# A change to a kernel

A Trainium2 kernel in raw Bass. Each change is traced through the code before it is run; then its result is given, and at the end why.

## The inputs

From the reference program:

~~~python
kernel_name = 'mk_flamingo_gated_d4_seqx_r4_ddd3a8'
~~~

The reference program's inputs, by name, type and shape:

~~~text
x: float32 [4, 512, 256]
ctx_512: float32 [4, 64, 128]
g_xattn: float32 [4]
g_ffn: float32 [4]
L0_xattn_Wk: float32 [256, 256]
L0_xattn_bk: float32 [256]
L0_xattn_Wq: float32 [256, 256]
L0_xattn_bq: float32 [256]
L0_xattn_Wv: float32 [256, 256]
L0_xattn_bv: float32 [256]
L0_xattn_Wck: float32 [128, 256]
L0_xattn_bck: float32 [256]
L0_xattn_Wcq: float32 [256, 256]
L0_xattn_bcq: float32 [256]
L0_xattn_Wcv: float32 [128, 256]
L0_xattn_bcv: float32 [256]
L0_xattn_Wp: float32 [256, 256]
L0_xattn_bp: float32 [256]
L0_ffn_W_fc: float32 [1024, 256]
L0_ffn_b_fc: float32 [1024]
L0_ffn_A_fc: float32 [16, 256]
L0_ffn_B_fc: float32 [1024, 16]
L0_ffn_W_proj: float32 [256, 1024]
L0_ffn_b_proj: float32 [256]
L0_ffn_A_proj: float32 [16, 1024]
L0_ffn_B_proj: float32 [256, 16]
L1_xattn_Wq: float32 [256, 256]
L1_xattn_Wkv: float32 [512, 128]
L1_xattn_Wo: float32 [256, 256]
L1_ffn_W_in: float32 [256, 1024]
L1_ffn_b_in: float32 [1024]
L1_ffn_W_out: float32 [1024, 256]
L1_ffn_b_out: float32 [256]
L2_xattn_Wq: float32 [256, 256]
L2_xattn_bq: float32 [256]
L2_xattn_Wk: float32 [128, 256]
L2_xattn_bk: float32 [256]
L2_xattn_Wv: float32 [128, 256]
L2_xattn_bv: float32 [256]
L2_ffn_w_g: float32 [256, 8]
L2_ffn_c_fc: float32 [8, 256, 1024]
L2_ffn_c_proj: float32 [8, 1024, 256]
L3_xattn_ln1_g: float32 [256]
L3_xattn_ln1_b: float32 [256]
L3_xattn_ln2_g: float32 [256]
L3_xattn_ln2_b: float32 [256]
L3_xattn_a1_wq: float32 [16, 256, 32]
L3_xattn_a1_wk: float32 [16, 256, 32]
L3_xattn_a1_wv: float32 [16, 256, 32]
L3_xattn_a1_li1_w: float32 [512, 256]
L3_xattn_a1_li1_b: float32 [256]
L3_xattn_a1_lnx_g: float32 [256]
L3_xattn_a1_lnx_b: float32 [256]
L3_xattn_a1_lny_g: float32 [256]
L3_xattn_a1_lny_b: float32 [256]
L3_xattn_a1_ln3_g: float32 [256]
L3_xattn_a1_ln3_b: float32 [256]
L3_xattn_a1_li2_w: float32 [256, 1024]
L3_xattn_a1_li2_b: float32 [1024]
L3_xattn_a1_li3_w: float32 [1024, 256]
L3_xattn_a1_li3_b: float32 [256]
L3_xattn_a2_wq: float32 [16, 256, 32]
L3_xattn_a2_wk: float32 [16, 128, 32]
L3_xattn_a2_wv: float32 [16, 128, 32]
L3_xattn_a2_li1_w: float32 [512, 256]
L3_xattn_a2_li1_b: float32 [256]
L3_xattn_a2_lnx_g: float32 [256]
L3_xattn_a2_lnx_b: float32 [256]
L3_xattn_a2_lny_g: float32 [128]
L3_xattn_a2_lny_b: float32 [128]
L3_xattn_a2_ln3_g: float32 [256]
L3_xattn_a2_ln3_b: float32 [256]
L3_xattn_a2_li2_w: float32 [256, 1024]
L3_xattn_a2_li2_b: float32 [1024]
L3_xattn_a2_li3_w: float32 [1024, 256]
L3_xattn_a2_li3_b: float32 [256]
L3_ffn_gate_w: float32 [16, 256]
L3_ffn_gate_bias: float32 [16]
L3_ffn_gate_proj: float32 [16, 352, 256]
L3_ffn_up_proj: float32 [16, 352, 256]
L3_ffn_down_proj: float32 [16, 256, 352]
L3_ffn_shared_gate_w: float32 [704, 256]
L3_ffn_shared_up_w: float32 [704, 256]
L3_ffn_shared_down_w: float32 [256, 704]
~~~

## The kernel

This version passes the check below. Parts that the changes do not touch are left out, as marked.

~~~python
import concourse.bass as bass
from concourse import mybir
from contextlib import ExitStack
F32 = mybir.dt.float32
U32 = mybir.dt.uint32
BF16 = mybir.dt.bfloat16
ALU = mybir.AluOpType
ACT = mybir.ActivationFunctionType
AX, AXY = mybir.AxisListType.X, mybir.AxisListType.XY
RMAX = bass.bass_isa.ReduceOp.max
P = 128
B, T, C = 4, 512, 256
QT = T // P
NT = B * QT
KC = C // P
TC, CC = 64, 128
H = 16
FF = 4 * C
FC = FF // P
# ... lines 20 to 24 left out
E2, CAP = 8, 640
# ... lines 26 to 28 left out
EPS = 1e-5
ROUND = 12582912.0
NEG = -1e30
PACKS = {
    "w0a": dict(wq=2 * 512, wk=2 * 512, wv=2 * 256, wcq=2 * 256, wck=256, wcv=256, wp=2 * 256,
                bq=4, bk=4, bcq=2, bck=2),
# ... lines 35 to 44 left out
ROWS = ["b0v", "b0cv", "b0p", "b0proj", "b1out", "b2v", "ln1g", "ln1b", "ln2g", "ln2b",
        "a1li1b", "a1li3b", "a2li1b", "a2li3b"]
NROWS = len(ROWS) * C + E3
# ... lines 48 to 55 left out
def width(pack):
    return sum(PACKS[pack].values())
def program(nc, x_in, ctxT_in, ctx_in, gates_in, packs_in, lora_in, rows_in, e2_in, e3_in,
            slots2, yslots2, slots3, yslots3, out):
    ctx = ExitStack()
    with ctx:
        def sems(stage, names):
            return dict(**{n: ctx.enter_context(nc.semaphore(f"{stage}_{n}")) for n in names.split()})
        LAY, at = {}, 0
# ... lines 65 to 71 stand in the diff
                   ("more", 1024)]
        for name, n in regions:
            LAY[name] = (at, n)
            at += n
        arena = ctx.enter_context(nc.sbuf_tensor("arena", [P, at], F32))
# ... lines 77 to 87 left out
        def region(name, off=0, n=None):
            a, size = LAY[name]
            n = size - off if n is None else n
            assert off + n <= at - a
            return arena[:, a + off:a + off + n]
        def view(name, pattern, start=0, cols=None, **k):
            return region(name, start, cols).rearrange(pattern, **k)
        PS = ctx.enter_context(nc.psum_tensor("PS", [P, 8, 512], F32))
        X = view("X", "p (t c) -> p t c", c=C)
        XN = view("V", "p (t c) -> p t c", 0, NT * C, c=C)
        XNT = view("V", "p (k n) -> p k n", 0, KC * NT * P, k=KC)
        ident = region("ident")
        ones = region("ones")
        small = region("small")
        tg = region("tgate")
        xn = view("xn", "p (t c) -> p t c", c=C)
        xT = view("xT", "p (k n) -> p k n", k=KC)
        xT2 = view("Pr", "p (k n) -> p k n", 2 * T, KC * T, k=KC)
        qT = view("qT", "p (k n) -> p k n", n=T)
        kT = view("kT", "p (k n) -> p k n", n=T)
        hT = arena[:, LAY["qT"][0]:LAY["qT"][0] + FC * T].rearrange("p (k n) -> p k n", n=T)
        PRB = [region("yT", i * 512, 512) for i in range(6)]
        BYLEN = {4: region("y", 0, 4 * 512), 3: region("PT", 0, 4 * 384), 2: region("more", 0, 4 * 256),
                 1: region("PT", 4 * 384, 4 * 128)}
        L3ROWS = 6 * C
        turned2 = region("rows", L3ROWS, 4 * 256)
        xn_of = [xn, view("rows", "p (t c) -> p t c", L3ROWS + 4 * C, QT * C, c=C)]
        row = {n: region("rows", i * C, C) for i, n in enumerate(ROWS)}
        gbias = region("rows", len(ROWS) * C, E3)
        def pack_views(names, start, name):
            off = start
            res = {}
            for pk in names:
                d = {}
                for k, n in PACKS[pk].items():
                    d[k] = region(name, off, n)
                    off += n
                res[pk] = dict(**d)
# ... lines 126 to 132 stand in the diff
        win = region("Pr", 0, 2 * FF)
        def kv_views(name, off, d):
            nch, heads = H * d // P, P // (2 * d)
            w = T + H * d
            both = region(name, off, B * w).rearrange("p (b w) -> p b w", b=B)
            kb = both[:, :, 0:T].rearrange("p b (c h n) -> p c b h n", c=nch, h=heads)
            vb = both[:, :, T:w].rearrange("p b (r e) -> p b r e", r=H // 2)
            return dict(k=kb, v=vb, d=d, nch=nch, heads=heads), off + B * w
# ... lines 141 to 143 left out
        def narrow(bank):
            half_ = B * TC
            return (lambda c: PS[:, bank, c * half_:(c + 1) * half_],
                    lambda b: PS[:, bank + 1 + b // 2, b % 2 * H * D0:(b % 2 + 1) * H * D0])
        for kv in (kv0, kv1):
# ... lines 149 to 158 left out
        ctxdup = region("ctx", 0, B * 2 * TC).rearrange("p (b j n) -> p b j n", b=B, j=2)
        ctxT = region("ctx", B * 2 * TC, B * TC)
        so = [0]
        def scratch(n):
            so[0] += n
            assert so[0] <= LAY["small"][1], so[0]
            return small[:, so[0] - n:so[0]]
        stats = scratch(QT * 6)
        mv = scratch(QT * 2)
        rstd = scratch(QT)
        varp = scratch(QT)
        nmax = scratch(64)
        rsum = scratch(64)
        rrec = scratch(64)
        amax = scratch(16)
        mhalf = scratch(4)
        em = scratch(2)
        parity = scratch(2)
        group16 = scratch(4)
        group32 = scratch(2)
        nothing = scratch(1)
        bqm = scratch(8)
        bk0 = scratch(2)
        carrier = scratch(1)
        cround = scratch(1)
        wcomb = scratch(NT * NX3)
# ... lines 185 to 190 stand in the diff
        xf = sems("features", "xn_ready xT_psum xT_act xT_dve")
        N_L01, N_D, N_E, N_F, N_CTX, N_G, N_H = 0, 12, 16, 20, 24, 25, 49
        J_D, J_E, J_F, J_G, J_H = 12, 16, 20, 24, 40
        class Chain:
            def __init__(self, eng, sem, base=0, it=None, per=0):
                self.eng, self.sem, self.base, self.it, self.per, self.n = eng, sem, base, it, per, 0
            def value(self, n):
                return self.base + (n if self.it is None else self.it * self.per + n)
            def mark(self, ins):
                ins.then_inc(self.sem, 1)
                self.n += 1
                return self.n
            def wait(self, n):
                self.eng.wait_ge(self.sem, self.value(n))
            def link(self, ins):
                self.wait(self.mark(ins))
            def close(self):
                assert self.it is None or self.n == self.per, f"{self.sem}: {self.n} steps, {self.per} said"
            def after(self, iterations=1):
                return self.base + self.n * iterations
        def dve_stats(src, tiles):
            nc.vector.memset(carrier, 0.0)
            for t in tiles:
                last = nc.vector.bn_stats(stats[:, 6 * t:6 * t + 6], src(t))
            return last
        def dve_norm(ch, it, src, dst, n=QT, first=0):
            v = nc.vector
            ch.link(dve_stats(src, range(first, n)))
            v.memset(carrier, 0.0)
            for t in range(n):
                last = v.bn_aggr(mv[:, 2 * t:2 * t + 2], stats[:, 6 * t:6 * t + 6])
            ch.link(last)
            v.tensor_scalar(varp[:, 0:n], mv3[:, 0:n, 1], EPS, None, ALU.add).then_inc(norm["var"], 1)
            v.wait_ge(norm["rstd"], it + 1)
            for t in range(n):
                last = v.tensor_scalar(dst(t), src(t), mv[:, 2 * t:2 * t + 1], rstd[:, t:t + 1],
                                       ALU.subtract, ALU.mult)
            return last
        def pool_norm(pool, it, n=QT):
            pool.wait_ge(norm["var"], it + 1)
            nc.gpsimd.tensor_tensor(rstd[:, 0:n], varp[:, 0:n], mhalf[:, 0:n], ALU.pow).then_inc(norm["rstd"], 1)
        def dve_moments(ch, j, src):
            ch.link(dve_stats(src, range(QT)))
            if j:
                nc.vector.wait_ge(xf["xn_ready"], j)
# ... lines 236 to 239 left out
            nc.vector.tensor_scalar(varp, mv3[:, :, 1], EPS, None, ALU.add).then_inc(norm["var"], 1)
        def pool_normed(pool, j, src, dst):
            pool_norm(pool, j)
            pool.wait_ge(norm["rstd"], j + 1)
# ... lines 244 to 247 left out
        def pe_to_features(src, nchunk, bank0):
            last = []
            for c in range(nchunk):
                for t in range(QT):
                    ins = nc.tensor.transpose(PS[:, bank0 + c, t * P:(t + 1) * P],
                                              src[:, t, c * P:(c + 1) * P], ident)
                last.append(ins)
            return last
        def pe_turn_x(pe, j, src, bank=6):
# ... lines 257 to 259 left out
        def pe_x_here(pe, j):
            pe.wait_ge(xf["xT_act"], j + 1)
            pe.wait_ge(xf["xT_dve"], j + 1)
        def pe_features(pe, j):
            pe_turn_x(pe, j, xn)
            pe_x_here(pe, j)
# ... lines 266 to 272 left out
        def act_context_values(act, s, kv):
            for b in range(B):
                act.wait_ge(s["kv_psum"], kv["v_here"](b))
                src = kv["v_at"](b).rearrange("p (r j e) -> p r j e", j=2, e=kv["d"])
                vb = kv["v"][:, b].rearrange("p r (j e) -> p r j e", j=2)
# ... lines 278 to 280 left out
        def dve_context(v, s, kv, bk, bv, tmp, ch, values=True):
            for c in range(kv["nch"]):
                v.wait_ge(s["kv_psum"], kv["k_here"](c))
                src = kv["k_at"](c).rearrange("p (b n) -> p b n", b=B)
# ... lines 285 to 291 left out
            for b in range(B if values else 0):
                v.wait_ge(s["kv_psum"], kv["v_here"](b))
                src = kv["v_at"](b)
                if bv is not None:
                    t = tmp[:, b * H * kv["d"]:(b + 1) * H * kv["d"]]
                    ch.link(nc.vector.tensor_tensor(t, src, bv, ALU.add))
                    src = t
                vb = kv["v"][:, b].rearrange("p r (j e) -> p r j e", j=2)
# ... lines 300 to 315 left out
        def turned(kt, causal):
            lo, hi = span(kt, causal)
            n = (hi - lo) // P
            home = turned2 if n == 2 and causal else BYLEN[n]
            return home.rearrange("p (h q) -> p h q", h=4)
# ... lines 321 to 324 left out
        def head_of(cfg, g, hh):
            c, turn = chunk_of(cfg, g)
            strip = (0, 2, 1, 3)[hh]
            rows = slice(64 * (strip // 2), 64 * (strip // 2) + 64)
# ... lines 329 to 394 left out
                        ins = nc.tensor.matmul(PS[:, cfg["bank"]["v"] + i % 2, 0:nv], cfg["xkv"][:, k, c * P:(c + 1) * P],
                                               cfg["wv"][:, k * nv:(k + 1) * nv], start=k == 0, stop=k == KC - 1)
# ... lines 397 to 399 left out
                        ins = nc.tensor.matmul(PS[:, cfg["bank"][what] + i % 2, :], w, src[:, k, :], start=k == 0, stop=k == KC - 1)
# ... lines 401 to 442 left out
            def scores(n, hhs):
                g, t = steps[n]
                w = widths(t, cfg["causal"])[1]
                for hh in hhs:
                    if n >= 1:
                        pe.wait_ge(s["probs"], tally(cfg, it, "probs", (n - 1) * 4 + hh + 1))
                    q, k, _ = head_of(cfg, g, hh)
                    ins = nc.tensor.matmul(PS[:, hh, 0:w], q[:, t * P:(t + 1) * P], k[:, 0:w],
                                           start=True, stop=not cfg["causal"])
                    if not cfg["causal"]:
                        ins.then_inc(s["scores"], 1)
                if cfg["causal"]:
                    for hh in hhs:
                        nc.tensor.matmul(PS[:, hh, t * P:w], ident16[:, :], causal16[:, :], start=False, stop=True
                                         ).then_inc(s["scores"], 1)
# ... lines 458 to 535 left out
        def dve_self(v, s, it, cfg, ch, between=None):
# ... lines 537 to 585 left out
                        nc.vector.tensor_copy(cfg["shares"].rearrange("p (n e) -> p n e", e=cfg["d"]),
                                              share.unsqueeze(2).to_broadcast([P, T // cfg["d"], cfg["d"]])
                                              ).then_inc(s["rrec"], 1)
# ... lines 589 to 610 left out
                    ins = nc.tensor.matmul(PS[:, cfg["bank"] + c, :], cfg["wq"][:, k * H * d + c * P:k * H * d + (c + 1) * P],
                                           xT[:, k, :], start=k == 0, stop=k == KC - 1)
# ... lines 613 to 731 left out
            nc.vector.tensor_reduce(rsum[:, folded:], region("Pr", last, 1024).rearrange("p (h n) -> p h n", n=TC),
                                    AX, ALU.add)
# ... lines 734 to 767 left out
        def dve_join(v, s, it, b, gate, ch, biased=None):
# ... lines 769 to 777 left out
        def dve_residual(v, s, it, b, bank0, gate, bias, ch, src=None):
# ... lines 779 to 832 left out
        def plain_copy_act():
            nc.scalar.activation(xT[:, 0, :], PS[:, 6, :], ACT.Copy).then_inc(xf["xT_act"], 1)
        def plain_copy_dve():
            nc.vector.tensor_copy(xT[:, 1, :], PS[:, 7, :]).then_inc(xf["xT_dve"], 1)
        def XT(j):
            return j * KC + KC
# ... lines 839 to 858 left out
            nc.tensor.matmul(PS[:, 3, 0:8], region("shift"), b0qk, start=True, stop=True).then_inc(cst["shifted"], 1)
# ... lines 860 to 862 left out
            nc.vector.tensor_scalar(bqm[:, 0:4:2], w0["bq"][:, 0:4:2], D0 ** -0.5, None, ALU.mult)
            nc.vector.tensor_scalar(bqm[:, 1:4:2], bqm[:, 4:6], D0 ** -0.5, None, ALU.mult)
            nc.vector.tensor_tensor(bk0, w0["bk"][:, 0:4:2], bqm[:, 6:8], ALU.add).then_inc(cst["masks"], 1)
# ... lines 866 to 877 left out
        odd3 = arena[:, LAY["kv"][0] + o3:LAY["kv"][0] + o3 + 4 * T].rearrange("p (c n) -> p c n", c=4)
# ... lines 879 to 884 left out
        def v0_on_dve(t, bank):
            of = PS[:, bank, 0:C].rearrange("p (h x e) -> p h x e", x=2, e=D0)
            bias = row["b0v"].rearrange("p (h x e) -> p h x e", x=2, e=D0)
# ... lines 888 to 919 left out
        dve_step = sems("dve", "step")["step"]
        done = sems("done", "stages")["stages"]
        STAGE = {n: i + 1 for i, n in enumerate("l01 l1ffn l2a route2 l2moe l3a route3".split())}
        sd = sems("l1ffn", "win_psum win_act win_dve amax amax_all scale xq_act xq h_psum h hq_act hq out_psum "
                           "used")
# ... lines 925 to 999 left out
        def dve_scale(v, i, ch):
# ... lines 1001 to 1005 left out
            nc.vector.reciprocal(ax[:, c + 3:c + 4], ax[:, c + 2:c + 3]).then_inc(sd["scale"], 1)
        def dve_l1ffn(v, base):
            s = sd
            v.memset(scratch(1), 0.0).then_inc(s["h"], 4)
# ... lines 1010 to 1012 left out
            with v.Fori(0, B) as b:
                ch = Chain(v, dve_step, base, b, 3)
                dve_norm(ch, N_D + b, lambda t: X[:, bass.ds(b * QT + t, 1), :].rearrange("p a c -> p (a c)"),
                         lambda t: xn[:, t, :]).then_inc(xf["xn_ready"], 1)
                v.wait_ge(xf["xn_ready"], b + (J_D + 1))
                ch.link(nc.vector.tensor_reduce(ax[:, bass.ds(b, 1)], xn, AXY, ALU.max, apply_absolute_value=True))
                v.wait_ge(xf["xT_psum"], XT(b + J_D))
                nc.vector.tensor_copy(XNT[:, 1, rows_of(b)], PS[:, 7, :]).then_inc(xf["xT_dve"], 1)
# ... lines 1021 to 1041 left out
            ch = Chain(v, dve_step, ch.after(B))
            dve_scale(v, 1, ch)
            for b in range(B + 1):
                for f in range(FC + 1) if b < B else ():
                    if f < FC:
                        v.wait_ge(s["hq_act"], b * FC + f + 1)
                        mark = ch.mark(nc.vector.tensor_scalar(hT[:, f, :], hT[:, f, :], ROUND, 32767.0,
                                                               ALU.subtract, ALU.min))
                    if f > 0:
                        ch.wait(mark if f == FC else mark - 1)
                        nc.vector.tensor_scalar(hT[:, f - 1, :], hT[:, f - 1, :], -32768.0, ax[:, 14:15],
                                                ALU.max, ALU.mult).then_inc(s["hq"], 1)
                if b > 0:
                    m = b - 1
                    for i in range(2):
                        v.wait_ge(s["out_psum"], m * 2 + i + 1)
                        prod = PS[:, OUT1[m % 2] + 2 * i:OUT1[m % 2] + 2 * i + 2, 0:C]
# ... lines 1059 to 1163 stand in the diff
        sr = sems("route", "lg lg_psum")
        s2m = sems("l2moe", "masks rank_psum diff ediff slots scattered x0 x1 xT_psum xT copied y0_stored y1_stored "
                   "first wa wb act_in hidden o_psum")
        s3m = sems("l3moe", "sig index chosen rank_psum slots scattered x0 x1 x2 w0 w1 w2 xT_psum xT copied "
                   "y0_stored y1_stored y2_stored gathered0 gathered1 gathered2 gathered3" + MOE_SEMS)
# ... lines 1169 to 1178 stand in the diff
        def pe_logits(pe, cfg):
            e = cfg["e"]
            def product(b):
                pe.wait_ge(xf["xT_act"], cfg["j0"] + b + 1)
                pe.wait_ge(xf["xT_dve"], cfg["j0"] + b + 1)
                if b >= 2:
                    pe.wait_ge(sr["lg"], cfg["r0"] + b - 1)
                for t in range(QT):
                    for k in range(KC):
                        ins = nc.tensor.matmul(PS[:, 4 + b % 2, t * e:(t + 1) * e], cfg["xts"][b][:, k, t * P:(t + 1) * P],
                                               cfg["w"][:, k * e:(k + 1) * e], start=k == 0, stop=k == KC - 1)
                ins.then_inc(sr["lg_psum"], 1)
            for b in range(B):
                pe.wait_ge(xf["xn_ready"], cfg["j0"] + b + 1)
                for ins in pe_to_features(cfg["keep"][:, b * QT:(b + 1) * QT, :], KC, (6, 2)[b % 2]):
                    ins.then_inc(xf["xT_psum"], 1)
                if b > 0:
                    product(b - 1)
            product(B - 1)
        def act_logits(act, cfg):
            for b in range(B):
                act.wait_ge(xf["xT_psum"], XT(cfg["j0"] + b))
                if b >= 2:
                    act.wait_ge(sr["lg_psum"], cfg["r0"] + b - 1)
                nc.scalar.activation(cfg["xts"][b][:, 0, :], PS[:, (6, 2)[b % 2], :], ACT.Copy).then_inc(xf["xT_act"], 1)
        def dve_logits(v, base, cfg):
            ch = Chain(v, dve_step, base)
            e = cfg["e"]
            for b in range(B + 1):
                if b < B:
                    dve_norm(ch, cfg["n0"] + b, lambda t: X[:, b * QT + t, :], lambda t: cfg["keep"][:, b * QT + t, :]
                             ).then_inc(xf["xn_ready"], 1)
                if b > 0:
                    m = b - 1
                    v.wait_ge(xf["xT_psum"], XT(cfg["j0"] + m))
                    if m >= 2:
                        v.wait_ge(sr["lg_psum"], cfg["r0"] + m - 1)
                    nc.vector.tensor_copy(cfg["xts"][m][:, 1, :], PS[:, (7, 3)[m % 2], :]).then_inc(xf["xT_dve"], 1)
                    if m >= 1:
                        copy_logits(v, cfg, m - 1)
            copy_logits(v, cfg, B - 1)
            v.wait_ge(sr["lg"], cfg["r0"] + B)
            return ch.after()
        def copy_logits(v, cfg, b):
            n = QT * cfg["e"]
            v.wait_ge(sr["lg_psum"], cfg["r0"] + b + 1)
            nc.vector.tensor_copy(cfg["lg"][:, b * n:(b + 1) * n], PS[:, 4 + b % 2, 0:n]).then_inc(sr["lg"], 1)
        def pool_logits(pool, cfg):
            for b in range(B):
                pool_norm(pool, cfg["n0"] + b)
        def dve_rank(ch, val, rank, e, n=NT):
# ... lines 1230 to 1246 left out
        lg2 = region("PT", 0, NT * E2)
        lg3 = region("PT", 0, NT * E3)
        chosen3 = temps[:, 4096 - NT * E3:]
        def dve_route2(v, base):
# ... lines 1251 to 1293 left out
            spare = temp(nseg)
# ... lines 1295 to 1316 left out
        def dve_route3(v, base):
# ... lines 1318 to 1350 left out
            wk = wcomb[:, 0:TOPK3 * NT].rearrange("p (k t) -> p k t", k=TOPK3)
# ... lines 1352 to 1716 left out
                nc.vector.tensor_copy(xsT3[i].rearrange("p k n -> p (k n)"), PS[:, 6, :]).then_inc(s["xT"], 1)
# ... lines 1718 to 1947 left out
            def scaled(name, stage, b, src, dst):
                n = N3(name, b)
                pool_norm(pool, n)
                pool.wait_ge(norm["rstd"], n + 1)
                for t in range(QT):
                    ins = g.tensor_scalar(dst[:, t, :], src(t), mv[:, 2 * t:2 * t + 1], rstd[:, t:t + 1],
                                          ALU.subtract, ALU.mult)
                ins.then_inc(xf["xn_ready"], 1)
# ... lines 1956 to 1997 left out
        def dve_l3a(v, base):
            ch = Chain(v, dve_step, base)
            V = nc.vector
            def affine(b, stage, src, g):
                dve_moments(ch, J3(stage, b), src)
                to = x1s[b % 2]
# ... lines 2004 to 2007 left out
            def affine_end(name, b, bb):
                to = x1s[b % 2]
# ... lines 2010 to 2014 left out
            def first(b):
                affine(b, 0, lambda t: X[:, b * QT + t, :], row["ln1g"])
# ... lines 2017 to 2019 left out
            def second(b):
                affine(b, 2, tiles_of(x1s[b % 2]), row["ln2g"])
# ... lines 2022 to 2033 left out
            def joined(stage, b):
                s, it = (sf, B + X3(stage // 2, b)) if stage % 2 else (so_, 2 * B + X3(stage // 2, b))
                to = x1s[b % 2] if stage % 2 else xns[b % 2]
# ... lines 2037 to 2057 left out
            def shift(b, t):
                dve_cross_shift(v, sc_, b + 2 * B, t, ch)
# ... lines 2060 to 2135 left out
            v.memset(scratch(1), 0.0).then_inc(done, 1)
# ... lines 2137 to 2145 left out
        def _(sp):
            sp.dma_start(X, x_in.rearrange("(t p) c -> p t c", p=P)).then_inc(ld["x"], 16)
            n = width("w0a")
            sp.dma_start(region("wa", 0, n), packs_in["w0a"]).then_inc(ld["w0a"], 16)
            sp.dma_start(region("ctx"), ctxT_in).then_inc(ld["ctx"], 16)
            every = rows_in.rearrange("a n -> (a n)")
            sp.dma_start(region("rows", 0, L3ROWS), every[0:L3ROWS].partition_broadcast(P)).then_inc(ld["small"], 16)
            sp.dma_start(region("gates"), gates_in.rearrange("a n -> (a n)").partition_broadcast(P)).then_inc(ld["small"], 16)
            sp.dma_start(lora, lora_in).then_inc(ld["small"], 16)
            sp.dma_start(region("wa", n + width("w0f"), width("w1a")), packs_in["w1a"]).then_inc(ld["w1a"], 16)
            sp.dma_start(region("wa", n, width("w0f")), packs_in["w0f"]).then_inc(ld["w0f"], 16)
            sp.dma_start(region("wf", 0, width("w1f")), packs_in["w1f"]).then_inc(ld["w1f"], 16)
            sp.wait_ge(cst["ready"], 1)
            sp.dma_start(slots2[0:S2, :].rearrange("(t p) c -> p t c", p=P),
                         zeros[:, :].unsqueeze(1).to_broadcast([P, S2 // P, C])).then_inc(ld["zeroed"], 16)
            sp.dma_start(yslots2[S2:S2 + P, :], zeros[:, :]).then_inc(ld["zeroed"], 16)
# ... lines 2162 to 2170 stand in the diff
                off += width(name)
# ... lines 2172 to 2177 stand in the diff
            sp_moe3(sp)
            for q in range(B):
                sp.wait_ge(s3m["acc"], 4 + 2 * NT + (q + 1) * TOPK3)
                sp.dma_start(out[q * T:(q + 1) * T, :].rearrange("(t p) c -> p t c", p=P), X[:, q * QT:(q + 1) * QT, :]
# ... lines 2182 to 2184 left out
        def _(pool):
            g = nc.gpsimd
            n = [0]
            def link(ins):
                n[0] += 1
                ins.then_inc(cst["step"], 1)
                pool.wait_ge(cst["step"], n[0])
# ... lines 2192 to 2220 left out
            def quantise_w1():
                pool.wait_ge(sq["w1scale"], 1)
                for i, w in enumerate((w1f["winT"], w1f["wout"])):
                    for f in range(0, FC, 2):
                        wf = w[:, f * C:(f + 2) * C].rearrange("p (f c) -> p f c", f=2)
                        inv, sc = (aw[:, o + 8 * i + f:o + 8 * i + f + 2].unsqueeze(2).to_broadcast([P, 2, C])
# ... lines 2227 to 2235 left out
            def scaled(stage, b):
                pool_normed(pool, J01(stage, b), lambda t: X[:, b * QT + t, :], xn_of[b % 2])
            def biased(stage, b):
                if stage < 2:
                    pool.wait_ge(xf["xn_ready"], J01(stage, b) + 1)
                    xr = X[:, b * QT:(b + 1) * QT, :]
                    nc.gpsimd.tensor_tensor(xr, xr, row[("b0p", "b0proj")[stage]].unsqueeze(1).to_broadcast([P, QT, C]),
                                            ALU.add).then_inc(norm["biased"], 1)
            def folded(stage, b, tiles):
                pool_cross(pool, sc_, X01(stage, b), tiles, folds)
            for a in range(0, B, 2):
                if a == 0:
# ... lines 2248 to 2250 left out
                    for to, of in ((wq0, w0["wq"]), (wk0, w0["wk"])):
                        to = to.rearrange("p (k h x e) -> p k h x e", k=4, h=4, x=2)
                        of = of.rearrange("p (k x h s) -> p k x h s", k=4, x=2, h=4)
# ... lines 2254 to 2273 left out
                normed(2, a + 1)
                folded(1, a, range(2, QT))
                folded(1, a + 1, range(2))
                if a + 2 < B:
# ... lines 2278 to 2286 stand in the diff
            pool_logits(pool, logits3())
            pool_moe3(pool)
        @block.tensor
        def _(pe):
# ... lines 2291 to 2298 left out
            pe_context(pe, s0k, kv0, w0["wck"], w0["wcv"], ctxT, lambda b: ctxdup[:, b].rearrange("p j n -> p (j n)"), w0_here)
# ... lines 2300 to 2302 left out
            pe_x_here(pe, J01(0, 0))
# ... lines 2304 to 2314 left out
            for a in range(0, B, 2):
# ... lines 2316 to 2360 left out
                pe_x_here(pe, J01(2, a + 1))
# ... lines 2362 to 2366 left out
                pe_cross_turns(pe, sc_, X01(1, a + 1), c1c, a + 1)
                if a + 2 < B:
                    turn_x(0, a + 2)
                pe_cross_values(pe, sc_, X01(1, a + 1), c1c, a + 1)
# ... lines 2371 to 2377 stand in the diff
            nc.tensor.matmul(PS[:, 1, 0:2 * NT * E2], ones, masks, start=True, stop=True
                             ).then_inc(s2m["rank_psum"], 1)
            pe.wait_ge(done, STAGE["route2"])
            pe_context3(pe)
# ... lines 2382 to 2385 left out
            pe_logits(pe, logits3())
# ... lines 2387 to 2390 left out
            pe.wait_ge(done, STAGE["route3"])
# ... lines 2392 to 2395 left out
        def _(act):
            act.wait_ge(ld["small"], 48)
            nc.scalar.activation(tg, region("gates"), ACT.Tanh).then_inc(gate_ready, 1)
            def turned_x(stage, b):
                act.wait_ge(xf["xT_psum"], XT(J01(stage, b)))
# ... lines 2401 to 2405 left out
            for a in range(0, B, 2):
# ... lines 2407 to 2421 left out
                for b in (a, a + 1):
                    act_cross_q(act, sc_, X01(1, b), c1c)
                    act_cross_probs(act, sc_, X01(1, b))
                    if b == a:
                        turned_x(2, a + 1)
                    elif a + 2 < B:
                        turned_x(0, a + 2)
# ... lines 2429 to 2435 stand in the diff
            act_moe2(act)
            act.wait_ge(ld["w3a"], 16)
            act.wait_ge(ld["w3b"], 16)
            act_l3a(act)
            act_logits(act, logits3())
# ... lines 2441 to 2446 left out
        def _(v):
            ch = Chain(v, dve_step)
            def moments(stage, b):
                dve_moments(ch, J01(stage, b), lambda t: X[:, b * QT + t, :])
            def turned_x(stage, b):
                v.wait_ge(xf["xT_psum"], XT(J01(stage, b)))
# ... lines 2453 to 2463 left out
            v.wait_ge(ld["small"], 48)
# ... lines 2465 to 2470 left out
            def widest(i):
# ... lines 2472 to 2476 left out
                if i:
                    v.memset(carrier, 0.0).then_inc(sq["amax"], 1)
            def widest_w1(i):
# ... lines 2480 to 2484 left out
                if i:
                    ch.link(nc.vector.tensor_scalar(aw[:, 16:32], aw[:, 0:16], 1e-8, 1.0 / 127.0, ALU.max, ALU.mult))
                    nc.vector.reciprocal(aw[:, 32:48], aw[:, 16:32]).then_inc(sq["w1scale"], 1)
            def quantise_w0(step):
# ... lines 2489 to 2493 left out
                w, inv, sc = (w0f["wfc"], w0f["wproj"])[i], amax[:, 8 + i:9 + i], amax[:, 4 + i:5 + i]
                first, second = ((inv, ROUND), (ROUND, 127.0), (-128.0, sc))[op]
# ... lines 2496 to 2502 left out
            def shift(stage, b, t):
                dve_cross_shift(v, sc_, X01(stage, b), t, ch)
            for a in range(0, B, 2):
# ... lines 2506 to 2555 left out
                shift(1, a + 1, 0)
                joined(2, a)
                shift(1, a + 1, 1)
                if a + 2 < B:
                    moments(0, a + 2)
                shift(1, a + 1, 2)
                shift(1, a + 1, 3)
                dve_cross_shares(v, sc_, X01(1, a + 1), c1c, ch, folds)
                if a + 2 < B:
                    turned_x(0, a + 2)
                dve_cross_y(v, sc_, X01(1, a + 1), c1c, ch)
            joined(2, B - 1)
            v.memset(scratch(1), 0.0).then_inc(done, 1)
# ... lines 2569 to 2575 stand in the diff
            base = dve_l3a(v, base)
            base = dve_logits(v, base, logits3())
            base = dve_route3(v, base)
            dve_shared3(v, 0)
            dve_moe3(v)
            dve_shared3(v, 1)
            dve_combine3(v)
def kernel(**inputs):
# ... lines 2584 to 2596 left out
    def heads(w):
        return w.transpose(1, 0, 2).reshape(w.shape[1], -1)
# ... lines 2599 to 2622 left out
    rows = [x0["bv"], x0["bcv"], x0["bp"], f0["b_proj"], f1["b_out"], x2["bv"], x3["ln1_g"], x3["ln1_b"],
            x3["ln2_g"], x3["ln2_b"], x3["a1_li1_b"], x3["a1_li3_b"], x3["a2_li1_b"], x3["a2_li3_b"], f3["gate_bias"]]
    ctx = a["ctx_512"]
    ctxT = ctx.transpose(2, 0, 1)
# ... lines 2627 to 2648 left out
    scratch = [nc.dram_tensor(name, (n, C), F32, kind="Internal").ap()
# ... lines 2650 to 2656 left out
~~~

## The check

Each version is built for the chip and then run in the instruction-level simulator with its race detector on. The run must end, and the outputs must be finite and agree with the reference within bounds. A version can fail by a data race, a semaphore race, a deadlock, NaN or inf, wrong values, a read of memory that it has not written, or a refusal by the build. The simulator fills memory that was never written with NaN and refuses most reads of bytes that still belong to an earlier tile.

## Change 1, to the kernel above

~~~diff
--- before.py
+++ after.py
@@ -65,7 +65,7 @@
         regions = [("X", NT * C), ("rows", NROWS),
                    ("ident", P), ("ones", P), ("causal", P), ("later", P), ("upto", P), ("shift", P), ("ctx", 3 * B * TC),
                    ("in16", 8), ("in64", 2), ("lower", E3 * E3), ("gates", 8),
-                   ("tgate", 8), ("small", 860),
+                   ("tgate", 8), ("small", 924),
                    ("qT", 4 * T), ("kT", 4 * T), ("V", QT * 512), ("y", QT * 512), ("spare", 1024),
                    ("xn", QT * C), ("xT", KC * T), ("yT", KC * T), ("Pr", 2 * 1024), ("PT", 2 * 1024),
                    ("kv", 10368), ("wa", width("w0a") + width("w0f") + width("w1a")), ("wf", 2 * 2048 + FC),
@@ -126,7 +126,8 @@
             return res
         W = pack_views(["w0a", "w0f", "w1a"], 0, "wa")
         W.update(pack_views(["w1f"], 0, "wf"))
-        W.update(pack_views(["w2a"], 0, "kv"))
+        W.update(pack_views(["w2a"], L3ROWS, "rows"))
+        assert L3ROWS + width("w2a") <= LAY["rows"][1]
         W3_OFF = width("w2a") + 64
         W.update(pack_views(["w3a", "w3b", "w3g"], W3_OFF, "kv"))
         KV3_OFF = W3_OFF + width("w3a") + width("w3b") + width("w3g")
@@ -185,6 +186,7 @@
         aw = scratch(3 * 16)
         ax = scratch(16)
         mv3 = mv.rearrange("p (t k) -> p t k", k=2)
+        mv_of, varp_of, rstd_of = ([scratch(QT * k) for _ in range(B)] for k in (2, 1, 1))
         ld = sems("ld", "zeroed x ctx small w0a w0f w1a w1f w2a w3a w3b w3g stored ctx3 rows")
         cst = sems("const", "step ready masks shifted packed")
         norm = sems("norm", "var rstd biased")
@@ -1059,105 +1061,266 @@
                         xt = X[:, m * QT + 2 * i:m * QT + 2 * i + 2, :]
                         ch.link(nc.vector.scalar_tensor_tensor(out=xt, in0=prod, scalar=tg[:, 5:6], in1=xt,
                                                                op0=ALU.mult, op1=ALU.add))
-            v.memset(scratch(1), 0.0).then_inc(done, 1)
+                    if m == B - 1:
+                        v.memset(scratch(1), 0.0).then_inc(done, 1)
+                    dve_moments2(ch, m)
             return ch.after()
-        s2 = sems("l2a", "kv_psum kv q_psum q vb scores shifted probs pT_psum pT heads")
+        s2 = sems("l2a", "kv_psum kv q_psum q added scores shifted probs pT_psum pT heads")
         w2 = W["w2a"]
         k2T = region("spare", 0, KC * B * TC).rearrange("p (c n) -> p c n", c=KC)
-        v2b = region("spare", KC * B * TC, C + 1)
-        v2 = region("Pr", 512, B * (C + 1)).rearrange("p (b e) -> p b e", b=B)
-        p2, pT2 = region("Pr", 0, QT * TC), region("PT", 0, QT * TC)
+        v2 = region("Pr", 512, B * C).rearrange("p (b e) -> p b e", b=B)
+        p2 = [region("Pr", i * QT * TC, QT * TC) for i in range(2)]
+        pT2 = [region("PT", 512 + i * QT * TC, QT * TC) for i in range(2)]
+        q2 = [odd3[:, KC * i:KC * (i + 1), :] for i in range(2)]
+        xn2 = [view(n, "p (t c) -> p t c", 0, QT * C, c=C) for n in ("xn", "more", "xT", "yT")]
+        xT_other = view("yT", "p (k n) -> p k n", k=KC)
+        xts2 = [xT, xT_other]
+        def xT_first(b):
+            return hT[:, KC * b:KC * (b + 1), :]
+        def x_rows(b):
+            return lambda t: X[:, b * QT + t, :]
+        def dve_moments2(ch, b):
+            ch.link(dve_stats(x_rows(b), range(QT)))
+            nc.vector.memset(carrier, 0.0)
+            for t in range(QT):
+                last = nc.vector.bn_aggr(mv_of[b][:, 2 * t:2 * t + 2], stats[:, 6 * t:6 * t + 6])
+            ch.link(last)
+            nc.vector.tensor_scalar(varp_of[b], mv_of[b].rearrange("p (t k) -> p t k", k=2)[:, :, 1], EPS, None, ALU.add
+                                    ).then_inc(norm["var"], 1)
+        def pool_power2(pool, n, b):
+            pool.wait_ge(norm["var"], n + b + 1)
+            nc.gpsimd.tensor_tensor(rstd_of[b], varp_of[b], mhalf, ALU.pow).then_inc(norm["rstd"], 1)
+        def pool_l2a(pool):
+            for b in range(B):
+                if b == 2:
+                    pool.wait_ge(done, STAGE["l1ffn"])
+                pool_power2(pool, N_E, b)
+                pool.wait_ge(norm["rstd"], N_E + b + 1)
+                for t in range(QT):
+                    ins = nc.gpsimd.tensor_scalar(xn2[b][:, t, :], X[:, b * QT + t, :], mv_of[b][:, 2 * t:2 * t + 1],
+                                                  rstd_of[b][:, t:t + 1], ALU.subtract, ALU.mult)
+                ins.then_inc(xf["xn_ready"], 1)
+            for b in range(B):
+                pool_power2(pool, N_F, b)
         def pe_l2a(pe):
             s = s2
-            pe.wait_ge(ld["w2a"], 16)
-            pe.wait_ge(done, STAGE["l1ffn"])
-            for c in range(KC):
-                nc.tensor.matmul(PS[:, c, 0:B * TC], w2["wk"][:, c * P:(c + 1) * P], ctxT, start=True, stop=True
-                                 ).then_inc(s["kv_psum"], 1)
-            for b in range(B):
-                nc.tensor.matmul(PS[:, 4 + b, 0:C], ctxdup[:, b].rearrange("p j n -> p (j n)"), w2["wv"],
-                                 start=True, stop=True).then_inc(s["kv_psum"], 1)
-            pe.wait_ge(s["kv"], KC + B)
-            with pe.Fori(0, B) as b:
-                pe_features(pe, b + J_E)
+            def turned(j, src):
+                pe.wait_ge(xf["xn_ready"], j + 1)
+                for ins in pe_to_features(src, KC, 6):
+                    ins.then_inc(xf["xT_psum"], 1)
+            def first(b):
+                turned(J_E + b, xn2[b])
+            def query(b):
+                pe_x_here(pe, J_E + b)
                 for c in range(KC):
                     for k in range(KC):
-                        ins = nc.tensor.matmul(PS[:, 6 + c, :], w2["wq"][:, k * C + c * P:k * C + (c + 1) * P],
-                                               xT[:, k, :], start=k == 0, stop=k == KC - 1)
+                        ins = nc.tensor.matmul(PS[:, 4 + c, :], w2["wq"][:, k * C + c * P:k * C + (c + 1) * P],
+                                               xT_first(b)[:, k, :], start=k == 0, stop=k == KC - 1)
                     ins.then_inc(s["q_psum"], 1)
+            def context():
+                pe.wait_ge(done, STAGE["l1ffn"])
+                for c in range(KC):
+                    nc.tensor.matmul(PS[:, 0, c * B * TC:(c + 1) * B * TC], w2["wk"][:, c * P:(c + 1) * P], ctxT,
+                                     start=True, stop=True).then_inc(s["kv_psum"], 1)
+                for b in range(B):
+                    nc.tensor.matmul(PS[:, 1 + b // 2, b % 2 * C:(b % 2 + 1) * C], ctxdup[:, b].rearrange("p j n -> p (j n)"),
+                                     w2["wv"], start=True, stop=True).then_inc(s["kv_psum"], 1)
+            def scores(b):
+                if b < 2:
+                    pe.wait_ge(s["kv"], KC + B)
+                else:
+                    pe.wait_ge(s["pT"], b - 1)
                 pe.wait_ge(s["q"], b * KC + KC)
                 for t in range(QT):
                     for c in range(KC):
-                        ins = nc.tensor.matmul(PS[:, 0, t * TC:(t + 1) * TC], qT[:, c, t * P:(t + 1) * P],
-                                               k2T[:, c, bass.ds(b * TC, TC)], start=c == 0, stop=c == KC - 1)
+                        ins = nc.tensor.matmul(PS[:, b % 2, t * TC:(t + 1) * TC], q2[b % 2][:, c, t * P:(t + 1) * P],
+                                               k2T[:, c, b * TC:(b + 1) * TC], start=c == 0, stop=c == KC - 1)
                 ins.then_inc(s["scores"], 1)
+            def probs(b):
                 pe.wait_ge(s["probs"], b + 1)
                 for i in range(2):
-                    ins = nc.tensor.transpose(PS[:, 1, i * P:(i + 1) * P], p2[:, i * P:(i + 1) * P], ident)
+                    ins = nc.tensor.transpose(PS[:, b % 2, (2 + i) * P:(3 + i) * P], p2[b % 2][:, i * P:(i + 1) * P], ident)
                 ins.then_inc(s["pT_psum"], 1)
+            def heads(b):
                 pe.wait_ge(s["pT"], b + 1)
-                pe.wait_ge(s["vb"], b + 1)
+                if b:
+                    pe.wait_ge(s["added"], b)
                 for t in range(QT):
                     half_rows = slice(TC * (t % 2), TC * (t % 2) + TC)
-                    ins = nc.tensor.matmul(PS[:, 2 + t, 0:C + 1], pT2[half_rows, (t // 2) * P:(t // 2 + 1) * P],
-                                           v2b[half_rows, :], start=True, stop=True)
+                    ins = nc.tensor.matmul(PS[:, 2 + t // 2, t % 2 * C:(t % 2 + 1) * C],
+                                           pT2[b % 2][half_rows, (t // 2) * P:(t // 2 + 1) * P], v2[half_rows, b, :],
+                                           start=True, stop=True)
                 ins.then_inc(s["heads"], 1)
+            def second(b):
+                if b:
+                    pe_x_here(pe, J_F + b - 1)
+                turned(J_F + b, XN[:, b * QT:(b + 1) * QT, :])
+            def product(b):
+                pe_x_here(pe, J_F + b)
+                if b >= 2:
+                    pe.wait_ge(sr["lg"], b - 1)
+                for t in range(QT):
+                    for k in range(KC):
+                        ins = nc.tensor.matmul(PS[:, 4 + b % 2, t * E2:(t + 1) * E2], xts2[b % 2][:, k, t * P:(t + 1) * P],
+                                               w2["wg"][:, k * E2:(k + 1) * E2], start=k == 0, stop=k == KC - 1)
+                ins.then_inc(sr["lg_psum"], 1)
+            pe.wait_ge(ld["w2a"], 16)
+            pe.wait_ge(norm["var"], N_E + 3)
+            first(0)
+            query(0)
+            first(1)
+            context()
+            scores(0)
+            query(1)
+            first(2)
+            probs(0)
+            scores(1)
+            query(2)
+            first(3)
+            heads(0)
+            probs(1)
+            scores(2)
+            query(3)
+            heads(1)
+            probs(2)
+            scores(3)
+            second(0)
+            heads(2)
+            probs(3)
+            second(1)
+            product(0)
+            heads(3)
+            second(2)
+            product(1)
+            second(3)
+            product(2)
+            product(3)
         def act_l2a(act):
             s = s2
-            with act.Fori(0, B) as b:
-                act.wait_ge(xf["xT_psum"], XT(b + J_E))
-                plain_copy_act()
+            def turned(j, to):
+                act.wait_ge(xf["xT_psum"], XT(j))
+                nc.scalar.activation(to, PS[:, 6, :], ACT.Copy).then_inc(xf["xT_act"], 1)
+            def first(b):
+                turned(J_E + b, xT_first(b)[:, 0, :])
+            def query(b):
+                for c in range(KC):
+                    act.wait_ge(s["q_psum"], b * KC + c + 1)
+                    nc.scalar.activation(q2[b % 2][:, c, :], PS[:, 4 + c, :], ACT.Identity, bias=w2["bq"][:, c:c + 1]
+                                         ).then_inc(s["q"], 1)
+            def probs(b):
                 act.wait_ge(s["shifted"], b + 1)
-                nc.scalar.activation(p2, p2, ACT.Exp).then_inc(s["probs"], 1)
+                nc.scalar.activation(p2[b % 2], p2[b % 2], ACT.Exp).then_inc(s["probs"], 1)
+            def turned_probs(b):
                 act.wait_ge(s["pT_psum"], b + 1)
-                nc.scalar.activation(pT2, PS[:, 1, 0:2 * P], ACT.Copy).then_inc(s["pT"], 1)
+                nc.scalar.activation(pT2[b % 2], PS[:, b % 2, 2 * P:4 * P], ACT.Copy).then_inc(s["pT"], 1)
+            def second(b):
+                if b >= 2:
+                    act.wait_ge(sr["lg_psum"], b - 1)
+                turned(J_F + b, xts2[b % 2][:, 0, :])
+            first(0)
+            query(0)
+            first(1)
+            probs(0)
+            query(1)
+            first(2)
+            turned_probs(0)
+            probs(1)
+            query(2)
+            first(3)
+            turned_probs(1)
+            probs(2)
+            query(3)
+            turned_probs(2)
+            probs(3)
+            second(0)
+            turned_probs(3)
+            second(1)
+            second(2)
+            second(3)
         def dve_l2a(v, base):
             s = s2
-            for c in range(KC):
-                v.wait_ge(s["kv_psum"], c + 1)
-                nc.vector.tensor_scalar(k2T[:, c, :], PS[:, c, 0:B * TC], w2["bk"][:, c:c + 1], None, ALU.add
-                                        ).then_inc(s["kv"], 1)
-            for b in range(B):
-                v.wait_ge(s["kv_psum"], KC + b + 1)
-                nc.vector.tensor_tensor(v2[:, b, 0:C], PS[:, 4 + b, 0:C], row["b2v"], ALU.add)
-                v.memset(v2[:, b, C:C + 1], 1.0).then_inc(s["kv"], 1)
-            v.wait_ge(s["kv"], KC + B)
-            def first_norm(b, ch):
-                dve_norm(ch, N_E + b, lambda t: X[:, bass.ds(b * QT + t, 1), :].rearrange("p a c -> p (a c)"),
-                         lambda t: xn[:, t, :]).then_inc(xf["xn_ready"], 1)
-            def batch_row(b, ch, last=False):
-                nc.vector.tensor_copy(v2b, v2[:, bass.ds(b, 1), :].rearrange("p b e -> p (b e)")).then_inc(s["vb"], 1)
-                v.wait_ge(xf["xT_psum"], XT(b + J_E))
-                plain_copy_dve()
+            ch = Chain(v, dve_step, base)
+            def turned(j, to):
+                v.wait_ge(xf["xT_psum"], XT(j))
+                nc.vector.tensor_copy(to, PS[:, 7, :]).then_inc(xf["xT_dve"], 1)
+            def first(b):
+                turned(J_E + b, xT_first(b)[:, 1, :])
+            def context():
+                v.wait_ge(s["kv_psum"], KC)
                 for c in range(KC):
-                    v.wait_ge(s["q_psum"], b * KC + c + 1)
-                    nc.vector.tensor_scalar(qT[:, c, :], PS[:, 6 + c, :], w2["bq"][:, c:c + 1], None, ALU.add
-                                            ).then_inc(s["q"], 1)
+                    nc.vector.tensor_scalar(k2T[:, c, :], PS[:, 0, c * B * TC:(c + 1) * B * TC], w2["bk"][:, c:c + 1], None,
+                                            ALU.add).then_inc(s["kv"], 1)
+                for b in range(B):
+                    v.wait_ge(s["kv_psum"], KC + b // 2 * 2 + 2)
+                    nc.vector.tensor_tensor(v2[:, b, :], PS[:, 1 + b // 2, b % 2 * C:(b % 2 + 1) * C], row["b2v"], ALU.add
+                                            ).then_inc(s["kv"], 1)
+            def four(of, b):
+                return of[:, b * QT:(b + 1) * QT]
+            def shift(b):
                 v.wait_ge(s["scores"], b + 1)
-                sc = PS[:, 0, 0:QT * TC].rearrange("p (t n) -> p t n", t=QT)
-                ch.link(nc.vector.tensor_reduce(nmax[:, 0:QT], sc, AX, ALU.max))
-                nc.vector.tensor_tensor(p2.rearrange("p (t n) -> p t n", t=QT), sc,
-                                        nmax[:, 0:QT].unsqueeze(2).to_broadcast([P, QT, TC]), ALU.subtract
+                if b >= 2:
+                    v.wait_ge(s["pT_psum"], b - 1)
+                sc = PS[:, b % 2, 0:QT * TC].rearrange("p (t n) -> p t n", t=QT)
+                ch.link(nc.vector.tensor_reduce(four(nmax, b), sc, AX, ALU.max))
+                nc.vector.tensor_tensor(p2[b % 2].rearrange("p (t n) -> p t n", t=QT), sc,
+                                        four(nmax, b).unsqueeze(2).to_broadcast([P, QT, TC]), ALU.subtract
                                         ).then_inc(s["shifted"], 1)
-                if not last:
-                    first_norm(b + 1, ch)
+            def shares(b):
+                v.wait_ge(s["probs"], b + 1)
+                ch.link(nc.vector.tensor_reduce(four(rsum, b), p2[b % 2].rearrange("p (t n) -> p t n", t=QT), AX, ALU.add))
+                ch.link(nc.vector.reciprocal(four(rrec, b), four(rsum, b)))
+                ch.link(nc.vector.tensor_scalar(four(rrec, b), four(rrec, b), tg[:, 2:3], None, ALU.mult))
+            def added(b):
                 v.wait_ge(s["heads"], b + 1)
-                ch.link(nc.vector.reciprocal(rrec[:, 0:QT].unsqueeze(2), PS[:, 2:2 + QT, C:C + 1]))
-                ch.link(nc.vector.tensor_scalar(rsum[:, 0:QT], rrec[:, 0:QT], tg[:, 2:3], None, ALU.mult))
                 for t in range(QT):
-                    xt = X[:, bass.ds(b * QT + t, 1), :].rearrange("p a c -> p (a c)")
-                    ins = nc.vector.scalar_tensor_tensor(out=xt, in0=PS[:, 2 + t, 0:C], scalar=rsum[:, t:t + 1],
-                                                         in1=xt, op0=ALU.mult, op1=ALU.add)
-                ch.link(ins)
-            ch = Chain(v, dve_step, base)
-            first_norm(0, ch)
-            base = ch.after()
-            with v.Fori(0, B - 1) as b:
-                ch = Chain(v, dve_step, base, b, 6)
-                batch_row(b, ch)
-                ch.close()
-            ch = Chain(v, dve_step, ch.after(B - 1))
-            batch_row(B - 1, ch, last=True)
+                    ins = nc.vector.scalar_tensor_tensor(out=X[:, b * QT + t, :], in0=PS[:, 2 + t // 2, t % 2 * C:(t % 2 + 1) * C],
+                                                         scalar=rrec[:, b * QT + t:b * QT + t + 1], in1=X[:, b * QT + t, :],
+                                                         op0=ALU.mult, op1=ALU.add)
+                ins.then_inc(s["added"], 1)
+                v.wait_ge(s["added"], b + 1)
+                dve_moments2(ch, b)
+            def scaled(b):
+                v.wait_ge(norm["rstd"], N_F + b + 1)
+                for t in range(QT):
+                    ins = nc.vector.tensor_scalar(XN[:, b * QT + t, :], X[:, b * QT + t, :], mv_of[b][:, 2 * t:2 * t + 1],
+                                                  rstd_of[b][:, t:t + 1], ALU.subtract, ALU.mult)
+                ins.then_inc(xf["xn_ready"], 1)
+            def second(b):
+                if b >= 2:
+                    v.wait_ge(sr["lg_psum"], b - 1)
+                turned(J_F + b, xts2[b % 2][:, 1, :])
+            def logits(b):
+                copy_logits(v, dict(e=E2, lg=lg2, r0=0), b)
+            first(0)
+            first(1)
+            context()
+            shift(0)
+            first(2)
+            shares(0)
+            shift(1)
+            first(3)
+            shares(1)
+            added(0)
+            shift(2)
+            scaled(0)
+            shares(2)
+            added(1)
+            shift(3)
+            second(0)
+            scaled(1)
+            shares(3)
+            added(2)
+            second(1)
+            logits(0)
+            scaled(2)
+            added(3)
+            second(2)
+            logits(1)
+            scaled(3)
+            second(3)
+            logits(2)
+            logits(3)
+            v.wait_ge(sr["lg"], B)
             v.memset(scratch(1), 0.0).then_inc(done, 1)
             return ch.after()
         MOE_SEMS = " wa wb act_in dve_in hidden o_psum acc used extra"
@@ -1169,10 +1332,6 @@
         gtile = hT.rearrange("p a n -> p (a n)")
         etile = region("Pr", 0, 4096)
         temps = region("spare", 0, 4096)
-        xT_other = view("yT", "p (k n) -> p k n", k=KC)
-        def logits2():
-            return dict(keep=XN, xts=[(xT, xT_other)[b % 2] for b in range(B)], w=w2["wg"], e=E2, lg=lg2,
-                        j0=J_F, n0=N_F, r0=0)
         def logits3():
             return dict(keep=XN3, xts=[XNT[:, :, b * T:(b + 1) * T] for b in range(B)], w=W["w3g"]["gw"], e=E3,
                         lg=lg3, j0=J_H, n0=N_H, r0=B)
@@ -2162,9 +2321,8 @@
             sp.dma_start(slots3.rearrange("(t p) c -> p t c", p=P),
                          zeros[:, :].unsqueeze(1).to_broadcast([P, NB3 * ST3, C])).then_inc(ld["zeroed"], 16)
             sp.wait_ge(done, STAGE["l01"])
-            sp.dma_start(region("rows", L3ROWS), every[L3ROWS:NROWS].partition_broadcast(P)).then_inc(ld["rows"], 16)
+            sp.dma_start(region("rows", L3ROWS, width("w2a")), packs_in["w2a"]).then_inc(ld["w2a"], 16)
             sp.wait_ge(done, STAGE["l1ffn"])
-            sp.dma_start(region("kv", 0, width("w2a")), packs_in["w2a"]).then_inc(ld["w2a"], 16)
             off = W3_OFF
             for name in ("w3a", "w3b", "w3g"):
                 sp.dma_start(region("kv", off, width(name)), packs_in[name]).then_inc(ld[name], 16)
@@ -2172,6 +2330,7 @@
             sp.wait_ge(done, STAGE["l2a"])
             sp.dma_start(ctok, ctx_in.rearrange("p (b c) -> p b c", b=B)).then_inc(ld["ctx3"], 16)
             sp.wait_ge(done, STAGE["route2"])
+            sp.dma_start(region("rows", L3ROWS), every[L3ROWS:NROWS].partition_broadcast(P)).then_inc(ld["rows"], 16)
             sp_moe2(sp)
             sp.wait_ge(done, STAGE["route3"])
             sp_shared3(sp)
@@ -2278,9 +2437,7 @@
                     normed(0, a + 2)
                 folded(1, a + 1, range(2, QT))
             pool_l1ffn(pool)
-            with pool.Fori(0, B) as b:
-                pool_norm(pool, N_E + b)
-            pool_logits(pool, logits2())
+            pool_l2a(pool)
             pool_scatter2(pool)
             pool_moe2(pool)
             pool_l3a(pool)
@@ -2371,7 +2528,6 @@
             out(1, B - 1, c1o)
             pe_l1ffn(pe)
             pe_l2a(pe)
-            pe_logits(pe, logits2())
             pe.wait_ge(s2m["masks"], 1)
             masks = temps[:, 2 * NT * E2:4 * NT * E2]
             nc.tensor.matmul(PS[:, 0, 0:2 * NT * E2], region("upto"), masks, start=True, stop=True)
@@ -2429,7 +2585,6 @@
                     act_cross_shares(act, sc_, X01(1, b), c1c)
             act_l1ffn(act)
             act_l2a(act)
-            act_logits(act, logits2())
             act.wait_ge(s2m["diff"], 1)
             diff = temps[:, 6 * NT * E2 + 2 * NT:6 * NT * E2 + 3 * NT]
             nc.scalar.activation(diff, diff, ACT.Exp).then_inc(s2m["ediff"], 1)
@@ -2569,7 +2724,6 @@
             base = ch.after()
             base = dve_l1ffn(v, base)
             base = dve_l2a(v, base)
-            base = dve_logits(v, base, logits2())
             base = dve_route2(v, base)
             base = dve_context3(v, base)
             dve_moe2(v)
~~~

### Trace

1. Hunks in order.
   - `small` grows from 860 to 924.
   - `w2a` moves from `kv` to `rows` at `L3ROWS`.
   - `mv_of`, `varp_of`, `rstd_of` are added.
   - The l1ffn tail gains `dve_moments2`, and `done` is now raised inside the loop.
   - The l2a stage is unrolled and pipelined over PSUM banks 0 to 7, with double-buffered `p2`, `pT2`, `q2`. `vb` is replaced by `added`, the ones column of `v2` goes, and route-2 logits are folded in.
   - `logits2` and its four calls go.
   - SP loads `w2a` after l01 and the late rows after route2.
   - Pool gains `pool_l2a`.

2. Space. The new scratch is B*(8+4+4) = 64 words, and 924-860 = 64. `stats` stays shared. `p2` spans Pr 0..511 and `v2` 512..1535 of 2048. `pT2` spans PT 512..1023 and `lg2` 0..127, so they are disjoint. `xT_first(3)` is `hT[:, 6:8]`, inside FC = 8. The new assert bounds `w2a` inside `rows`.

3. Are the `w2a` bytes in `rows` free? `turned2` and `xn_of[1]` live there in l01, and `sp.wait_ge(done, STAGE["l01"])` precedes the load. `b2v` is row 5, inside the first six, loaded earlier. The late rows overwrite `w2a` only after route2, past the last `product(3)`: `v.wait_ge(sr["lg"], B)` precedes the l2a `done`. The consumer's wait on `ld["rows"]` is left out.

4. Norm counters. DVE raises `var` four times for E from l1ffn and four for F from `added`. N_E = 16 and N_F = 20, ending at 24. Pool raises `rstd` E0..E3, then F0..F3. Could DVE's F0 increment of `xn_ready` precede Pool's E3? `first(3)` on DVE waits for E3's transposes and stands before `added(0)` and `scaled(0)`, so no.
   Does `added(b)` rewrite X or `mv_of[b]` under Pool's reads? It waits `heads(b)`, which follows q, the E transposes and `xn_ready`. Ordered.

5. Early start during l1ffn. PE waits `var` at N_E+3, meaning batch 2's residual is read. Batch 3's output banks, `OUT1[1]`, may still be unread while PE writes 6/7 and 4/5. The value of OUT1 is left out; with batch 3 in 0..3 this is safe, and `context()` on 0..2 waits for `done`. ACT's write of `hT[:, 0]` follows the transposes' increment, after PE's earlier matmuls, which complete in program order. Pool's early writes go to `xn` and `more`; the xT and yT writes wait for `done`. Other l1ffn users of `more` are left out.

6. Banks 6/7. `first(1)` follows `query(0)`, whose `pe_x_here` needs both evacuations of E0; `first(3)` follows `query(2)`. `second(0)` follows `query(3)`, and each later `second` waits on F b-1. Banks 4/5: `query(1)` follows `scores(0)`, which waits q >= 2; `query(3)` follows `scores(2)`, q >= 6. `product(0)` follows `scores(3)`, q >= 8, and `product(2)` waits lg >= 1. Each reuse has its wait.

7. Banks 0/1. `context` puts k in bank 0 and v in banks 1 and 2. `scores(0)` and `scores(1)` wait kv >= 6 = KC+B. DVE waits kv_psum 2, 4, 4, 6, 6, so it never reads a bank PE still fills. `probs(0)` transposes into columns 256..511 of bank 0 after `probs` >= 1, hence after DVE's read. `scores(2)` waits pT >= 1 and `scores(3)` pT >= 2, so ACT has emptied the bank. Nothing overlaps.

8. SBUF reuse. `shift(2)` waits pT_psum >= 1 before rewriting `p2[0]`. `turned_probs(2)` rewrites `pT2[0]` after `probs(2)`, which PE runs after `heads(0)`. ACT's `query(2)` rewrites `q2[0]` after PE's `query(2)`, which follows `scores(0)`. `xts2[0]` = xT is rewritten at F0, after `first(3)`, past E2's read. The offset of `odd3` is left out.

9. Deadlock walk.
   - Start: DVE `first(1)` needs PE past `query(0)`, which needs only the E0 copies.
   - Middle: DVE `added(0)` needs `heads(0)`; ACT reaches `turned_probs(0)` after `first(2)`, which DVE and PE have passed. `shift(3)` needs `scores(3)`, with q = 8 after ACT `probs(2)`, which needs `shift(2)`, earlier on DVE.
   - End: `added(3)` needs PE past `product(0)`, which needs F0 copies made before it. `product(3)` needs lg >= 2, raised at `logits(1)` before `second(3)`.
   - No cycle appears.

10. The new head layout. `half_rows = slice(TC * (t % 2), TC * (t % 2) + TC)` takes rows 0..63 for t = 0 and 64..127 for t = 1. Both operands start at partition 0 or 64, so K = 64 and the two matmuls lie in different row groups. The old output was `PS[:, 2 + t, 0:C + 1]`, one bank per t. The new one is `PS[:, 2 + t // 2, t % 2 * C:(t % 2 + 1) * C]`: t = 0 and t = 1 both write bank 2, columns 0..255 and 256..511, on all four quadrants; t = 2 and t = 3 both write bank 3.

11. Does anything order the pair? Only the last matmul carries `then_inc(s["heads"], 1)`; no wait stands between t = 0 and t = 1. The Trainium skill's TensorE page says matmuls on distinct row groups run concurrently, about 4 ns apart, though they complete in program order. Its PSUM page says different row tiles may not access one bank at the same time, that software must synchronise them, and that such writes raise PSUM_COLLISION at four or more columns. Here there are 256 columns. Disjoint columns do not help, since the rule is per bank and quadrant. This repeats for every b.

12. Values. The sum from `shares` replaces the ones column. `rrec` is linked through reciprocal and the gate multiply before `added` reads it. `added` waits on itself before the moments. The arithmetic agrees with the removed form.

13. Weighing. Waits, counts and buffers close on the printed lines, apart from OUT1, other users of `more`, the offset of `odd3` and the consumer's wait on `ld["rows"]`, which are left out. The standing fault is the pair of row tiles writing one bank in `heads`, met first at `heads(0)`. It is forecast as an unordered PSUM bank conflict. The doubt is whether the check models TensorE against itself; if it does not, the version would likely pass.

Verdict before the run: it fails with a data race (chance of passing: 45 in 100).

### Result

The version failed with a data race.

~~~text
PsumBankConflict: PSUM bank conflict (core 0): PE WRITE(PS) and the earlier PE WRITE(PS) both use PSUM bank 2, partitions 0-31, and nothing orders them: the earlier instruction is PE instruction #2734 and engine PE is only synchronized with PE instructions through #2713. PSUM collision: two Tensor Engine matmuls from different row tiles (stationary operands at SBUF partitions 0 and 64, tiling mode 64x128) write the same PSUM bank quadrant (partitions 0-127 and 0-127) without ordering. The PE array runs different row tiles of one tiling mode concurrently; on trn2 this is NRT error 1004 (PSUM_COLLISION) at 4 or more fp32 columns per matmul and silently wrong sums at 1-2 columns.
Prior Instruction I-5142 :  PE Matmult wait:S[l2a_pT]>=1 out=[dt.float32@PS_set+1024:[[4096, 128], [1, 256]]] in=[dt.float32@arena_set+23238:[[52066, 64], [1, 256]], dt.float32@arena_set+25286:[[52066, 64], [1, 128]]] start_tensor_calc=True stop_tensor_calc=True tile_size=(64, 128) tile_position=(0, 0) 
Current Instruction I-5143 :  PE Matmult out=[dt.float32@PS_set+1280:[[4096, 128], [1, 256]]] in=[dt.float32@arena_set+3355462:[[52066, 64], [1, 256]], dt.float32@arena_set+3357510:[[52066, 64], [1, 128]]] start_tensor_calc=True stop_tensor_calc=True tile_size=(64, 128) tile_position=(64, 0) 
~~~

## Trying a fix

Steps 10 and 11 found it: I-5142 and I-5143 are `heads(0)`, t = 0 and 1, at tile positions (0, 0) and (64, 0), both in bank 2. Choosing the bank by `t % 2` gives each row tile its own; `added` must follow.

~~~diff
--- before.py
+++ after.py
@@ -1148,5 +1148,5 @@
                 for t in range(QT):
                     half_rows = slice(TC * (t % 2), TC * (t % 2) + TC)
-                    ins = nc.tensor.matmul(PS[:, 2 + t // 2, t % 2 * C:(t % 2 + 1) * C],
+                    ins = nc.tensor.matmul(PS[:, 2 + t % 2, t // 2 * C:(t // 2 + 1) * C],
                                            pT2[b % 2][half_rows, (t // 2) * P:(t // 2 + 1) * P], v2[half_rows, b, :],
                                            start=True, stop=True)
@@ -1274,5 +1274,5 @@
                 v.wait_ge(s["heads"], b + 1)
                 for t in range(QT):
-                    ins = nc.vector.scalar_tensor_tensor(out=X[:, b * QT + t, :], in0=PS[:, 2 + t // 2, t % 2 * C:(t % 2 + 1) * C],
+                    ins = nc.vector.scalar_tensor_tensor(out=X[:, b * QT + t, :], in0=PS[:, 2 + t % 2, t // 2 * C:(t // 2 + 1) * C],
                                                          scalar=rrec[:, b * QT + t:b * QT + t + 1], in1=X[:, b * QT + t, :],
                                                          op0=ALU.mult, op1=ALU.add)
~~~

Row tile 0 now writes only bank 2 and row tile 64 only bank 3, in columns 0..511. The `added` wait still separates batches, and `added` reads the same places. No count or space changes. The remaining risk is a later fault that the stop at `heads(0)` hid, such as an overlap through `odd3` or `more`; the printed waits after it appear to close, so a pass is likely. Chance of passing: 84 in 100.

The patched version passed the check.

The run confirms that giving each row tile its own bank ends the conflict and that nothing later in the program fails the check; the patched version was not run on a chip. The patch cures the fault: it adds no wait and keeps the pipelining and the two-bank layout, so the change gives up nothing. Both hunks are needed together, since `added` must read where `heads` writes.

## Why change 1 failed

The rule that decides is on the Trainium skill's PSUM page: matmuls from different row tiles may not write one bank and quadrant at the same time, disjoint columns or not, and software must keep them apart. Before the change `PS[:, 2 + t, 0:C + 1]` gave every t a bank of its own. A run on a chip would be exposed to it: the page measured the collision error for writes this wide.

The trace in hindsight. The forecast was right. Steps 10 and 11 decided it, and they hold. The result settles the doubt of step 13, "whether the check models TensorE against itself": it does. Step 5 rested on left-out lines for `OUT1` and the other users of `more`, and step 8 for the offset of `odd3`; the patched version leaves those places unchanged and passed, so the check found no fault in them.

To carry over. When matmul outputs are packed closer in PSUM, list for each matmul the start partition of its stationary operand beside its output bank: two different row tiles of one tiling mode with no wait or explicit drain between them must not share a bank and quadrant, even at disjoint columns.
